# A change to a kernel

A Trainium2 kernel in Tile. Each change is traced through the code before it is run; then its result is given, and at the end why.

## The inputs

The reference program's inputs, by name, type and shape:

~~~text
x: float32 [4096, 256]
adj: float32 [4096, 4096]
L0_gnn_W: float32 [256, 256]
L0_gnn_b: float32 [256]
L0_gnn_a: float32 [8, 64]
L1_gnn_weight: float32 [256, 256]
L1_gnn_bias: float32 [256]
L2_gnn_W1: float32 [64, 256]
L2_gnn_W2: float32 [64, 64]
L2_gnn_W3: float32 [64, 256]
L2_gnn_U1: float32 [2, 256, 256]
L2_gnn_U2: float32 [2, 256, 256]
L2_gnn_ln_g: float32 [256]
L2_gnn_ln_b: float32 [256]
L3_gnn_W: float32 [512, 256]
L3_gnn_b: float32 [256]
~~~

## The kernel

This version passes the check below. Parts that the changes do not touch are left out, as marked.

~~~python
import math
from contextlib import ExitStack
import concourse.bass as bass
import concourse.tile as tile
from concourse import mybir
from concourse._compat import with_exitstack
from concourse.masks import make_identity
F32 = mybir.dt.float32
I32 = mybir.dt.int32
F32R = mybir.dt.float32r
BF16 = mybir.dt.bfloat16
FP8 = mybir.dt.float8e4
# ... lines 13 to 18 left out
PSUM = bass.MemoryType.PSUM
DRAM = bass.MemoryType.DRAM
P = 128
# ... lines 22 to 30 left out
TOPS = 40
# ... lines 32 to 36 left out
class Net:
# ... lines 38 to 40 left out
        self.N, self.D = self.x.shape
        self.NB = self.N // P
        assert self.D == 256 and self.N % 1024 == 0 and self.N <= 4096
        self.rows = lambda a: a.rearrange("(b p) d -> p b d", p=P)
    def constants(self):
        nc = self.nc
        pool = self.ctx.enter_context(self.tc.tile_pool(name="const", bufs=1))
        self.ident = pool.tile([P, P], F32, name="ident")
# ... lines 49 to 67 left out
    def layernorm(self, pool, dst, src, engine=None):
# ... lines 69 to 72 left out
    def transposed(self, psum, pool, src, name, bufs=2, out=None):
        nc = self.nc
        n = src.shape[1]
        if out is None:
            out = pool.tile([P, 2, n * P], F32, name=name, bufs=bufs)
        for c in range(2):
            ps = psum.tile([P, 512], F32, name="ps_tp")
            for q in range(n):
                nc.tensor.transpose(ps[:, q * P:(q + 1) * P], src[:, q, c * P:(c + 1) * P], self.ident)
            nc.scalar.copy(out[:, c, :], ps[:, :n * P])
        return out
# ... lines 84 to 92 left out
    def split(self, dst, src):
        self.nc.scalar.copy(dst[:, 0, :], src)
        self.nc.vector.tensor_sub(dst[:, 1, :], src, dst[:, 0, :].bitcast(F32))
    def open_x(self):
        pool = self.ctx.enter_context(self.tc.tile_pool(name="x", bufs=1, side="right"))
        self.X = pool.tile([P, self.NB, self.D], F32, name="X")
    def open_split(self):
        pool = self.ctx.enter_context(self.tc.tile_pool(name="split", bufs=1))
        self.XD = pool.tile([P, self.NB, 2, self.D], F32R, name="XD")
# ... lines 102 to 107 stand in the diff
        self.IT = min(1024, N)
        self.nad = pool.tile([N // self.IT, P, NB, self.IT], U8, name="nad")
        self.adjs = pool.tile([self.NB, P, self.NB, P], F32, name="adjs")
    def keep(self, pool, a, b, g, G=8):
        nc = self.nc
        to = self.adjs[b, :, g * G:(g + 1) * G, :]
        k = b - g * G
        if not 0 <= k < G:
            nc.sync.dma_start(to, a.bitcast(F32))
            return
        own = pool.tile([P, P], F32R, name="adj_own")
        nc.gpsimd.tensor_add(own, a[:, k, :].bitcast(F32), self.ident)
        nc.sync.dma_start(to[:, k, :], own.bitcast(F32))
        for part in (slice(0, k), slice(k + 1, G)):
            if part.start < part.stop:
                nc.sync.dma_start(to[:, part, :], a[:, part, :].bitcast(F32))
    def adj_product(self, pool, ps, b, rhs, bufs=3, G=4):
# ... lines 125 to 140 left out
    def adj_pieces(self, pool, nas, b, G=8):
        nc = self.nc
        at = b * P % self.IT
        if at == 0:
            nas[:] = self.bytes_of(pool, b)
        pieces = []
# ... lines 147 to 155 left out
    def layer0(self):
        nc, tc, NB, D, N = self.nc, self.tc, self.NB, self.D, self.N
        H, C = 8, 32
        C1 = C + 1
        IT = min(1024, N)
        Q = IT // P
        keep = self.ctx.enter_context(tc.tile_pool(name="l0k", bufs=1, space=DRAM))
        self.fits = keep.tile([1, 1], I32, name="fits")
        with ExitStack() as ctx:
            pool = ctx.enter_context(tc.tile_pool(name="l0", bufs=1))
            dram = ctx.enter_context(tc.tile_pool(name="l0d", bufs=1, space=DRAM))
# ... lines 167 to 182 left out
            X, xr = self.X, self.rows(self.x)
            gp = ctx.enter_context(tc.tile_pool(name="l0gm", bufs=1))
            work = ctx.enter_context(tc.tile_pool(name="l0w", bufs=2))
            psum = ctx.enter_context(tc.tile_pool(name="l0ps", bufs=2, space=PSUM))
# ... lines 187 to 262 left out
        with self.tc.If(self.nc.values_load(self.fits, min_val=0, max_val=1) == 0):
            self.general0()
    def factors0(self, wp, ps, both, nlc, fac):
        nc, NB = self.nc, self.NB
# ... lines 267 to 272 left out
        pt = ps.tile([P, 512], F32, name="ps_tp")
# ... lines 274 to 302 left out
    def sums0(self, both, nlc, fac, lpd, nad, zd, gmd, then):
        nc, tc, NB, D, N = self.nc, self.tc, self.NB, self.D, self.N
        H, C = 8, 32
        C1 = C + 1
        W = H * C1
        IT = min(1024, N)
        with ExitStack() as ctx:
            wp = ctx.enter_context(tc.tile_pool(name="l0a", bufs=1))
            work = ctx.enter_context(tc.tile_pool(name="l0aw", bufs=2))
            pre = ctx.enter_context(ExitStack())
            ps = pre.enter_context(tc.tile_pool(name="l0aps", bufs=1, space=PSUM))
# ... lines 314 to 329 left out
            src = wp.tile([P, NB, 2, 2, W], F32R, name="src")
# ... lines 331 to 346 left out
                xT = work.tile([P, 2, 2 * P], F32, name="xT")
# ... lines 348 to 388 left out
            psz = ctx.enter_context(tc.tile_pool(name="l0apz", bufs=4, space=PSUM))
# ... lines 390 to 405 left out
            G = 4
            for b in range(0, NB, 2):
                it, i = divmod(b * P, IT)
                pz = [psz.tile([P, 2, 512], F32, name="pz") for _ in range(2)]
# ... lines 410 to 440 left out
    def general0(self):
        nc, tc, NB, D, X = self.nc, self.tc, self.NB, self.D, self.X
        H, C = 8, 32
        C1 = C + 1
        IT = 512
        Q = IT // P
        G = min(8, NB)
        with ExitStack() as ctx:
# ... lines 449 to 457 left out
            with ExitStack() as pre:
                wp = pre.enter_context(tc.tile_pool(name="l0pre", bufs=1))
                ps = pre.enter_context(tc.tile_pool(name="l0ps", bufs=2, space=PSUM))
# ... lines 461 to 487 left out
            ep = ctx.enter_context(tc.tile_pool(name="l0e", bufs=2))
            ps_bc = ctx.enter_context(tc.tile_pool(name="l0bc", bufs=2, space=PSUM))
            ps_o = ctx.enter_context(tc.tile_pool(name="l0o", bufs=2, space=PSUM))
            ps_t = ctx.enter_context(tc.tile_pool(name="l0t", bufs=1, space=PSUM))
            ps_z = ctx.enter_context(tc.tile_pool(name="l0z", bufs=1, space=PSUM))
            with tc.For_i(0, NB, Q) as i0:
# ... lines 494 to 503 left out
                for q in range(Q):
                    pz = ps_z.tile([P, 512], F32, name="pz")
# ... lines 506 to 513 left out
                def largest(h):
# ... lines 515 to 522 left out
                    pt = ps_t.tile([P, 512], F32, name="pt")
# ... lines 524 to 544 left out
                def attend(h, bc, e0):
                    po = ps_o.tile([C1, IT], F32, name="po")
                    for g in range(NB // 2):
                        e1 = ep.tile([P, 2, IT], F32, name="e1", bufs=3)
                        e2 = ep.tile([P, 2, IT], F32, name="e2", bufs=2)
# ... lines 550 to 564 left out
                    pt = ps_t.tile([P, 512], F32, name="pt")
# ... lines 566 to 575 left out
                ahead = largest(0)
                for h in range(H):
                    now, ahead = ahead, (largest(h + 1) if h + 1 < H else None)
                    attend(h, *now)
                xs = X[:, bass.ds(i0, Q), :]
# ... lines 581 to 587 left out
    def layer1(self):
        nc, tc, NB, D, X = self.nc, self.tc, self.NB, self.D, self.X
        with self.ctx1 as ctx:
            pool, w1, bias, dg = self.pool1, self.weight1, self.bias1, self.diagr
            work = ctx.enter_context(tc.tile_pool(name="l1w", bufs=2))
            psum = ctx.enter_context(tc.tile_pool(name="l1ps", bufs=2, space=PSUM))
            XD = self.XD
            for g in range(NB // 4):
                xT = self.transposed(psum, work, X[:, 4 * g:4 * g + 4, :], "xT")
                for q in range(4):
# ... lines 598 to 601 left out
                    self.split(XD[:, 4 * g + q], ps[:, :D])
            pd = psum.tile([P, 512], F32, name="ps_sup")
            for jc in range(NB):
                nc.tensor.matmul(pd, dg[:, jc:jc + 1].to_broadcast([P, P]), XD[:, jc].rearrange("p s d -> p (s d)"),
                                 start=(jc == 0), stop=(jc == NB - 1))
            row = pool.tile([P, D], F32, name="row1")
            nc.vector.tensor_add(row, pd[:, :D], bias)
            nc.vector.tensor_add(row, row, pd[:, D:])
            nas = []
            ahead = self.adj_pieces(work, nas, 0)
            for b in range(NB):
                ps = psum.tile([P, 512], F32, name="ps_adj")
                now, ahead = ahead, None
                for g, a in enumerate(now):
                    self.keep(work, a, b, g)
                    for k in range(8):
                        jc = g * 8 + k
                        nc.tensor.matmul(ps, a[:, k, :], XD[:, jc].rearrange("p s d -> p (s d)"),
                                         start=(jc == 0), stop=(jc == NB - 1))
                if b + 1 < NB:
                    ahead = self.adj_pieces(work, nas, b + 1)
                xb = X[:, b:b + 1, :]
                nc.vector.tensor_add(xb[:, 0], xb[:, 0], ps[:, :D])
# ... lines 625 to 630 stand in the diff
        HALF = N // 2
        with ExitStack() as ctx:
            pool = ctx.enter_context(tc.tile_pool(name="l2", bufs=1))
            work = ctx.enter_context(tc.tile_pool(name="l2w", bufs=2))
            psum = ctx.enter_context(tc.tile_pool(name="l2ps", bufs=2, space=PSUM))
            ps1 = ctx.enter_context(tc.tile_pool(name="l2ps1", bufs=1, space=PSUM))
            dram = ctx.enter_context(tc.tile_pool(name="l2d", bufs=1, space=DRAM))
            xo = self.xo
            wt = pool.tile([P, 2, 2, D], F32, name="wt")
            wkq = pool.tile([P, 2, 2, A], F32, name="wkq")
            es = [pool.tile([P, 4096], F32, name=f"e{i}") for i in range(3)]
            pre = es[0]
# ... lines 643 to 648 left out
            for c in range(2):
                pt = psum.tile([P, 512], F32, name="ps_tp")
                nc.tensor.transpose(pt[:A, :P], aw1[:, c, :], self.ident)
                nc.scalar.copy(w1[:, c, :], pt[:A, :P])
            for c in range(2):
                pt = psum.tile([P, 512], F32, name="ps_tp")
# ... lines 655 to 657 left out
            affine = pool.tile([P, D], F32, name="affine")
# ... lines 659 to 666 left out
            kT = pool.tile([P, N], F32R, name="kT")
            consts = [math.log(math.sqrt(2 * math.pi) / N), *QUANTILE, -FEW, 0.5 * N, 14.0, 0.75, 0.5, 400.0, CENTRAL[1]]
# ... lines 669 to 677 left out
            above = pool.tile([P, NB], F32, name="above")
            cuts = pool.tile([P, NB], F32, name="cuts")
            hids = pool.tile([P, NB], F32, name="hids")
            ties = pool.tile([P, NB], F32, name="ties")
            M = N // 256
            T = N // 512
# ... lines 684 to 722 stand in the diff
                    for q in range(4):
                        nc.tensor.transpose(pr[:, q * A:(q + 1) * A], qs[:A, g * 512 + q * P:g * 512 + (q + 1) * P],
                                            self.ident[:A, :A])
                    nc.vector.tensor_copy(kr[:, 4 * g:4 * g + 4, :A],
# ... lines 727 to 733 stand in the diff
                nc.vector.tensor_copy(sums[:, 0], pm[A:A + 1, :A])
                nc.vector.tensor_scalar_mul(sums[:, 1], sums[:, 0], -1.0 / N / N)
                pc = psum.tile([P, 512], F32, name="ps_tp")
                nc.tensor.matmul(pc[:, :2 * A + 1], id2.rearrange("p s m -> p (s m)"), mom1, start=True, stop=True)
                nc.vector.tensor_copy(mom, pc[:, :2 * A + 1])
                for c in range(N // 1024):
                    cols = slice(c * 1024, (c + 1) * 1024)
                    kc = qs[:A, cols]
                    nc.vector.tensor_scalar(kc, kc, mom[:A, 2 * A:], None, op0=ALU.subtract)
                    nc.scalar.copy(kT[:A, cols], kc)
                    nc.vector.tensor_sub(kT[A:, cols], kc, kT[:A, cols].bitcast(F32))
                pc = psum.tile([P, 512], F32, name="ps_tp")
                nc.tensor.matmul(pc[:A, :A], sums[:, 0], sums[:, 1], start=True, stop=True)
                nc.vector.tensor_add(mom1[:, A:2 * A], mom1[:, A:2 * A], pc[:A, :A])
# ... lines 748 to 754 stand in the diff
                    for q in range(4):
                        b = 4 * g + q
                        nc.tensor.matmul(pg[:, q * P:(q + 1) * P], qs[A:, b * P:(b + 1) * P], mom[A:, :P],
                                         start=True, stop=True)
                    pg = pg.rearrange("p (q m) -> p q m", q=4)
                    t = qg[:, g % 4 * 256:g % 4 * 256 + 256].rearrange("p (q m) -> p q m", q=4)
                    nc.scalar.copy(t, pg[:, :, :A])
                    nc.vector.tensor_mul(t, t, pg[:, :, A:])
                    nc.vector.tensor_reduce(hvar[:, 4 * g:4 * g + 4], t, AX.X, ALU.add)
# ... lines 764 to 775 left out
            def product(q, out, **exp):
                e2 = out.rearrange("p (c n) -> p c n", n=1024)
                for c in range(HALF // 512):
                    pl = psum.tile([P, 2, 512], F32, name="ps_logit", bufs=2)
# ... lines 780 to 783 left out
                    to = e2[:, c]
# ... lines 785 to 808 left out
            def guessed(step, b):
                above = ABOVE[step]
                e = es[b % 3][:, :N]
                Z = Zs[:, b:b + 1]
# ... lines 813 to 854 left out
                if b < 2:
                    for k in range(4):
                        rest(k)
                    junk = work.tile([P, N], BF16, name="v", bufs=1)
                    nc.vector.scalar_tensor_tensor(junk, e, c1, e, op0=ALU.is_ge, op1=ALU.mult, accum_out=S1)
                else:
                    fs = small("fs", 4)
                    for s in range(2):
                        for i, f in ((0, AF.Relu), (2, AF.Sign)):
# ... lines 864 to 867 left out
                            yield
# ... lines 869 to 874 left out
                fma(c2, S1, ri, w)
                if step == 0:
                    return c2, low, far, thr
                c, gw, sq, lows = (small(n, bufs=2) for n in ("c3", "gw", "sq", "lows"))
# ... lines 879 to 884 stand in the diff
                nc.scalar.mul(gw, gw, ic)
                nc.scalar.activation(sq, gw, AF.Square)
                nc.scalar.mul(gw, gw, ic)
                fma(sq, sq, 1.0, cs[:, 11:12])
                nc.scalar.mul(sq, sq, ri)
                nc.scalar.mul(lows, c, 0.3)
                return c, lows, far, thr, S1, gw, sq
            def nucleus(step, b, c, low, far, thr, S1=None, gw=None, sq=None):
                e = es[b % 3][:, :N]
                Z = Zs[:, b:b + 1]
# ... lines 895 to 940 left out
                kept = small("kept", TOPS, 1)
                nc.vector.tensor_scalar(kept, bef[:, :TOPS], thr, None, op0=ALU.is_lt)
                nc.vector.scalar_tensor_tensor(tmp, top, cut, kept, op0=ALU.is_equal, op1=ALU.mult, accum_out=K)
                r = small("inv", bufs=3)
                nc.vector.tensor_mul(tmp, kept, bef[:, 1:])
                nc.vector.tensor_reduce(r, tmp, AX.X, ALU.max)
                nc.vector.scalar_tensor_tensor(r, Z, 1e-12, r, op0=ALU.mult, op1=ALU.max)
# ... lines 948 to 951 left out
                nc.vector.tensor_reduce(nxt, tmp, AX.X, ALU.min)
                nc.vector.tensor_tensor(nxt, nxt, hi, ALU.min)
                nc.vector.tensor_scalar(rest, cand, cut, None, op0=ALU.is_equal)
                with nc.allow_low_precision(reason="counts up to 16"):
                    nc.vector.tensor_reduce(tin[:, b, :], rest.rearrange("p (j k) -> p j k", k=16), AX.X, ALU.add)
                nc.vector.tensor_tensor_scan(tto[:, b, :], ones.to_broadcast([P, T]), tin[:, b, :], 0.0,
                                             op0=ALU.mult, op1=ALU.add)
                edge = small("edge", T)
                nc.vector.tensor_scalar(edge, tto[:, b, :], K, nxt, op0=ALU.is_gt, op1=ALU.mult)
                nc.vector.tensor_scalar(edge, edge, cut, None, op0=ALU.max)
                yield
                for j in range(T):
# ... lines 964 to 984 stand in the diff
                nc.vector.tensor_scalar(tmp, Zs, 1e30, None, op0=ALU.is_lt)
                nc.vector.scalar_tensor_tensor(ok, Zs, 1e-20, tmp, op0=ALU.is_gt, op1=ALU.mult)
                nc.vector.scalar_tensor_tensor(ok, cuts, 0.0, ok, op0=ALU.is_gt, op1=ALU.mult)
                nc.vector.tensor_tensor(tmp, hids, cuts, ALU.is_lt)
                nc.vector.tensor_mul(ok, ok, tmp)
                nc.vector.tensor_scalar_mul(tmp, Zs, TOP_P)
                nc.vector.tensor_tensor(tmp, above, tmp, ALU.is_lt)
                nc.vector.tensor_mul(ok, ok, tmp)
                nc.vector.tensor_sub(tto, tto, ties.unsqueeze(2).to_broadcast([P, NB, T]))
                nc.vector.tensor_sub(tin, tto, tin)
                flat = lambda t: t.rearrange("p b m -> p (b m)")
                nc.vector.tensor_scalar(flat(tto), flat(tto), 0.0, None, op0=ALU.is_gt)
                nc.vector.scalar_tensor_tensor(flat(tto), flat(tin), 0.0, flat(tto), op0=ALU.is_lt, op1=ALU.mult)
                nc.vector.tensor_reduce(tmp, tto, AX.X, ALU.max)
                nc.vector.scalar_tensor_tensor(ok, tmp, 0.0, ok, op0=ALU.is_equal, op1=ALU.mult)
                pt = psum.tile([P, 512], F32, name="ps_tp")
                nc.tensor.transpose(pt[:NB, :P], ok, self.ident)
                each = work.tile([NB, 1], F32, name="each", bufs=1)
                nc.vector.tensor_reduce(each, pt[:NB, :P], AX.X, ALU.min)
                pt = psum.tile([P, 512], F32, name="ps_tp")
                nc.tensor.transpose(pt[:1, :NB], each, self.ident[:NB, :NB])
                row = work.tile([1, NB + 1], I32, name="row", bufs=1)
                nc.vector.tensor_copy(row[:, :NB], pt[:1, :NB])
                nc.vector.tensor_reduce(row[:, NB:], pt[:1, :NB], AX.X, ALU.min)
                nc.sync.dma_start(rowd, row)
                return rowd
            def exact_scores(b, e=None):
                q = work.tile([P, 2, P], F32R, name="q", bufs=2)
                nc.sync.dma_start(q.bitcast(F32), qd[:, :, bass.ds(b * P, P)])
                if e is None:
                    e = es[(NB - 2) % 3][:, :N]
                whole(product(q, e))
                nb = work.tile([P, 1], F32, name="nb", bufs=1)
                nc.vector.tensor_reduce(nb, e, AX.X, ALU.max)
                nc.vector.tensor_scalar(nb, nb, -1.0, LOG_LIFT, op0=ALU.mult, op1=ALU.add)
                Z = work.tile([P, 1], F32, name="Z", bufs=1)
                nc.scalar.activation(e, e, AF.Exp, bias=nb, accum_out=Z)
                return e, Z
            def exact_nucleus(e, Z):
                CH = 1024
                thr = work.tile([P, 1], F32, name="thr", bufs=1)
                nc.vector.tensor_scalar_mul(thr, Z, TOP_P)
                junk = work.tile([P, N], BF16, name="v", bufs=1)
                t, cand = start[:, 0:1], start[:, 1:2]
                for bit in range(FREE_BITS - 1, -1, -1):
                    S = work.tile([P, 1], F32, name="S", bufs=1)
                    nc.vector.scalar_tensor_tensor(junk, e, cand.bitcast(F32), e, op0=ALU.is_ge, op1=ALU.mult,
                                                   accum_out=S)
                    ok = work.tile([P, 1], I32, name="ok", bufs=1)
                    nc.vector.tensor_tensor(ok, S, thr, ALU.is_ge)
                    t2 = work.tile([P, 1], I32, name="t2", bufs=3)
                    nc.vector.scalar_tensor_tensor(t2, ok, bit, t, op0=ALU.logical_shift_left, op1=ALU.bitwise_or)
                    t = t2
                    if bit:
                        cand = work.tile([P, 1], I32, name="candb")
                        nc.vector.tensor_single_scalar(cand, t, 1 << (bit - 1), op=ALU.bitwise_or)
                tf = t.bitcast(F32)
                S = work.tile([P, 1], F32, name="S", bufs=1)
                nc.vector.scalar_tensor_tensor(junk, e, tf, e, op0=ALU.is_gt, op1=ALU.mult, accum_out=S)
                lim = work.tile([P, 2], F32, name="lim", bufs=1)
                nc.vector.reciprocal(lim[:, 1:2], tf)
                nc.vector.tensor_sub(lim[:, 0:1], thr, S)
                nc.vector.tensor_mul(lim[:, 0:1], lim[:, 0:1], lim[:, 1:2])
                nc.vector.tensor_scalar_mul(lim[:, 1:2], tf, -1.0)
                sums = work.tile([P, N // CH], F32, name="sums", bufs=1)
                before = -1.0
                for c in range(N // CH):
                    ec = e[:, c * CH:(c + 1) * CH]
                    two = work.tile([P, 2, CH], F32, name="v", bufs=1)
                    eq, cnt = two[:, 0, :], two[:, 1, :]
                    nc.vector.tensor_scalar(eq, ec, tf, None, op0=ALU.is_equal)
                    nc.vector.tensor_tensor_scan(cnt, ones.to_broadcast([P, CH]), eq, before, op0=ALU.mult, op1=ALU.add)
                    last = work.tile([P, 1], F32, name="last", bufs=1)
                    nc.vector.tensor_copy(last, cnt[:, CH - 1:CH])
                    before = last
                    nc.vector.scalar_tensor_tensor(eq, cnt, lim[:, 0:1], eq, op0=ALU.is_ge, op1=ALU.mult)
                    nc.vector.scalar_tensor_tensor(ec, ec, tf, ec, op0=ALU.is_ge, op1=ALU.mult)
                    nc.vector.scalar_tensor_tensor(ec, eq, lim[:, 1:2], ec, op0=ALU.mult, op1=ALU.add,
                                                   accum_out=sums[:, c:c + 1])
                r = work.tile([P, 1], F32, name="r", bufs=1)
                nc.vector.tensor_reduce(r, sums, AX.X, ALU.add)
                nc.vector.scalar_tensor_tensor(r, Z, 1e-12, r, op0=ALU.mult, op1=ALU.max)
                nc.vector.reciprocal(r, r)
                return r
            def turn(e, g):
                pt = psum.tile([P, 512], F32, name="ps_tp")
                for k in range(4):
                    jc = 4 * g + k
                    nc.tensor.transpose(pt[:, k * P:(k + 1) * P], e[:, jc * P:(jc + 1) * P], self.ident)
                aT = work.tile([P, 512], F32, name="aT", bufs=2)
                nc.scalar.copy(aT, pt)
                return aT
            def gather(pa, aT, g):
                for k in range(4):
                    jc = 4 * g + k
                    nc.tensor.matmul(pa[:, :D], aT[:, k * P:(k + 1) * P], X[:, jc, :],
                                     start=(jc == 0), stop=(jc == NB - 1))
            def attention(e):
                pa = ps1.tile([P, 512], F32, name="ps_a")
                for g in range(NB // 4):
                    gather(pa, turn(e, g), g)
                return pa
            def diffusion(step, b):
# ... lines 1088 to 1099 stand in the diff
                nc.scalar.mul(dif, pr[:, D:], rdeg[:, at(b)])
                nc.vector.scalar_tensor_tensor(dif, pr[:, :D], rdeg[:, at(b)], dif, op0=ALU.mult, op1=ALU.add)
                yield
# ... lines 1103 to 1109 stand in the diff
                yield
                nc.scalar.dma_start(xfd[b], part.bitcast(F32))
            def result(steps):
                try:
                    next(steps)
                except StopIteration as end:
                    return end.value
            def whole(steps):
                while True:
                    try:
                        next(steps)
                    except StopIteration as end:
                        return end.value
            def turned(src, ps):
                for c in range(2):
                    nc.tensor.transpose(ps[:, c * P:(c + 1) * P], src[:, c * P:(c + 1) * P], self.ident)
                xT = work.tile([P, 2, P], F32, name="xT")
                nc.scalar.copy(xT.rearrange("p c i -> p (c i)"), ps[:, :2 * P])
                return xT
            def weighted(xT, pz):
                for c in range(2):
                    nc.tensor.matmul(pz, xT[:, c, :], wt[:, c].rearrange("p k m -> p (k m)"),
                                     start=(c == 0), stop=(c == 1))
                return pz
# ... lines 1134 to 1161 stand in the diff
                nc.gpsimd.tensor_mul(hb, hb, affine)
                nc.gpsimd.tensor_add(hb, hb, xb[:, 1])
                yield
                self.layernorm(work, h, h, nc.gpsimd)
                yield
# ... lines 1167 to 1211 stand in the diff
                        edge = nucleus(step, b + 1, *guess)
                        if ahead:
                            score, guessing = scores(b + 2, q), guessed(step, b + 2)
                        beside = diffusion(step, b + 1)
                        close, kept = None, None
                        for s in range(8):
                            if s == 0:
                                if b:
                                    if step == 0:
                                        store(b - 1, pa, rs.pop(b - 1))
                                    else:
                                        close = closing(b - 1, pa, rs.pop(b - 1), bases.pop(b - 1))
                                        next(close)
                                difs = diffused(b, pr, xb)
                                next(difs)
                                pa = ps1.tile([P, 512], F32, name="ps_a")
                            if s < 2 and ahead:
                                next(score)
                                next(score)
                                if s == 1:
                                    next(score, None)
                            if step == 1 and b - 2 in done:
                                if s == 2:
                                    pl = psum.tile([P, 2, 512], F32, name="ps_logit", bufs=2)
                                    xT = turned(done[b - 2][:, 0], pl[:, 0])
                                elif s == 3:
                                    pz = weighted(xT, pl[:, 1])
                            for _ in range(pieces[s]):
                                next(beside)
# ... lines 1241 to 1246 stand in the diff
                                    done[b - 1] = v
                            if step == 0:
                                if s == 2:
# ... lines 1250 to 1263 stand in the diff
                            if s < 6:
                                v = result(edge)
                                if v is not None:
                                    rs[b + 1] = v
                            if s < 6:
# ... lines 1269 to 1295 stand in the diff
        G = 8
        with ExitStack() as ctx:
            pool = ctx.enter_context(tc.tile_pool(name="l3", bufs=1))
            work = ctx.enter_context(tc.tile_pool(name="l3w", bufs=2))
            psum = ctx.enter_context(tc.tile_pool(name="l3ps", bufs=4, space=PSUM))
# ... lines 1301 to 1304 left out
            out = self.rows(self.out)
            nas = []
            def product(ps, a, jc):
                nc.tensor.matmul(ps, a[jc // G][:, jc % G, :], self.XD[:, jc].rearrange("p s d -> p (s d)"),
                                 start=(jc == 0), stop=(jc == NB - 1))
            def products(b):
                ps = psum.tile([P, 512], F32, name="ps_adj")
                a = pieces.pop(b)
# ... lines 1313 to 1315 left out
            def close(b, ps, a, done=False):
                if not done:
# ... lines 1318 to 1330 left out
            pieces = {b: self.adj_pieces(work, nas, b) for b in range(2)}
# ... lines 1332 to 1389 left out
~~~

## The check

Each version is built for the chip and then run in the instruction-level simulator with its race detector on. The run must end, and the outputs must be finite and agree with the reference within bounds. A version can fail by a data race, a semaphore race, a deadlock, NaN or inf, wrong values, a read of memory that it has not written, or a refusal by the build. The simulator fills memory that was never written with NaN and refuses most reads of bytes that still belong to an earlier tile. Tile gives a tile its slot at its first write; tiles of one tag take their slots in the order in which the code first writes them, while other ready work may be reordered; a deadlock over slots is found when the kernel is built. The race detector takes semaphore waits and drains, with what follows from them, as order. Queue order serves between TensorE's matmuls and transposes, except in the row-tile case below; on another engine it does not order a compute instruction's write after an earlier compute instruction's read, whatever the distance. It also counts as data races, when nothing orders them, two engines on one PSUM bank and 32-partition quadrant, reads included; two matmuls from different row tiles of one tiling mode into one bank and quadrant; and two Pool instructions in which different Q7 cores both read or both write the same 16 partitions, the cores being counted from each operand's start partition. A wait on an engine's compute instruction covers its earlier compute instructions. Most reads of SBUF or PSUM bytes last written under another tensor's name are refused, padding included.

## Change 1, to the kernel above

~~~diff
--- before.py
+++ after.py
@@ -102,6 +102,7 @@
     def out_space(self):
         pool = self.ctx.enter_context(self.tc.tile_pool(name="xos", bufs=1, space=DRAM))
         self.xo = pool.tile([self.NB, P, 2, self.D], F32, name="xo")
+        self.xd = pool.tile([self.NB, P, 2, self.D], F32, name="xd")
     def adj_space(self):
         N, NB = self.N, self.NB
         pool = self.ctx.enter_context(self.tc.tile_pool(name="adjs", bufs=1, space=DRAM))
@@ -625,6 +626,7 @@
                 nc.vector.tensor_add(xb[:, 0], xb[:, 0], ps[:, D:])
                 nc.vector.tensor_add(xb[:, 0], xb[:, 0], row)
                 self.layernorm(work, xb, xb)
+                nc.gpsimd.dma_start(self.xd[b, :, 0, :], xb[:, 0])
     def layer2(self):
         nc, tc, NB, D, X, N = self.nc, self.tc, self.NB, self.D, self.X, self.N
         A = 64
@@ -684,39 +686,48 @@
             tin = pool.tile([P, NB, T], BF16, name="tin")
             tto = pool.tile([P, NB, T], BF16, name="tto")
             qd = dram.tile([P, 2, N], F32, name="qd")
-            xd = dram.tile([NB, P, 2, D], F32, name="xd")
+            xd = self.xd
             pd = dram.tile([NB, P, D], F32, name="pd")
             xad = dram.tile([NB, P, D], F32, name="xad")
             xfd = dram.tile([NB, P, 2, D], F32, name="xfd")
+            xtd = dram.tile([NB, P, 2, D], F32, name="xtd")
             rowd = dram.tile([1, NB + 1], I32, name="rowd")
             XD = self.XD
-            for b in range(NB):
-                nc.scalar.dma_start(xd[b, :, 0, :], X[:, b, :])
             def at(b):
                 return bass.ds(b, 1)
-            def keys(src):
-                ws, qg, qs = es
+            def held(step, b, n):
+                src = X if step else es[1].rearrange("p (b d) -> p b d", d=D)
+                b = b if step else b % 16
+                return src[:, b:b + n, :].rearrange("p q (c m) -> p q c m", c=2)
+            def keys(step, src):
+                ws, _, qs = es
                 kr = ws[:, 0:NB * (A + 1)].rearrange("p (b m) -> p b m", m=A + 1)
                 kept = work.tile([P, 2048], F32, name="v", bufs=1)
                 mom = kept[:, :2 * A + 1]
                 mom1 = kept[:A, 136:265]
                 id2 = kept[:A, 272:400].rearrange("p (s m) -> p s m", s=2)
                 sums = kept[A:A + 1, 400:528].rearrange("p (s m) -> p s m", s=2)
+                qps = [t[A:, c:c + 1024].rearrange("p (s m) -> p s m", s=2) for t, c in ((kept, 1024), (ws, 3072))]
                 for s in range(2):
                     nc.vector.tensor_copy(id2[:, s, :], self.ident[:A, :A])
                 nc.vector.tensor_copy(mom1[:, :A], self.ident[:A, :A])
                 nc.vector.memset(kr[:, :, A:A + 1], 1.0)
                 for g in range(NB // 4):
-                    xT = qg[:, g % 2 * 1024:g % 2 * 1024 + 1024].rearrange("p (c m) -> p c m", c=2)
-                    self.transposed(psum, work, src[:, 4 * g:4 * g + 4, :], None, out=xT)
+                    yield
+                    xT = held(step, 4 * g, 4)
+                    pl = psum.tile([P, 2, 512], F32, name="ps_logit", bufs=2)
+                    for c in range(2):
+                        for q in range(4):
+                            nc.tensor.transpose(pl[:, c, q * P:(q + 1) * P], src[:, 4 * g + q, c * P:(c + 1) * P], self.ident)
+                    nc.scalar.copy(xT.rearrange("p q c m -> p c q m"), pl.rearrange("p c (q m) -> p c q m", q=4))
                     cols = slice(g * 512, (g + 1) * 512)
                     pk = psum.tile([P, 512], F32, name="ps_tp")
                     for c in range(2):
-                        nc.tensor.matmul(pk, wkq[:, c].rearrange("p t m -> p (t m)"), xT[:, c, :],
+                        nc.tensor.matmul(pk, wkq[:, c].rearrange("p t m -> p (t m)"), xT[:, :, c, :],
                                          start=(c == 0), stop=(c == 1))
                     nc.vector.tensor_copy(qs[:A, cols], pk[:A, :])
                     nc.scalar.copy(qs[A:, cols], pk[A:, :])
-                    qp = qg[A:, 2048 + g % 2 * 1024:2048 + g % 2 * 1024 + 1024].rearrange("p (s m) -> p s m", s=2)
+                    qp = qps[g % 2]
                     nc.scalar.copy(qp[:, 0].bitcast(F32R), pk[A:, :])
                     nc.vector.tensor_sub(qp[:, 1].bitcast(F32R), qs[A:, cols], qp[:, 0])
                     pr = psum.tile([P, 512], F32, name="ps_tp")
@@ -727,7 +738,7 @@
                                           pr[:, :4 * A].rearrange("p (q m) -> p q m", q=4))
                     for t in range(2):
                         nc.sync.dma_start(qd[t * A:(t + 1) * A, :, cols], qp)
-                pm = ps1.tile([P, 512], F32, name="ps_a")
+                pm = ps1.tile([P, 512], F32, name="ps_r")
                 for b in range(NB):
                     nc.tensor.matmul(pm[:A + 1, :A + 1], kr[:, b, :], kr[:, b, :], start=(b == 0), stop=(b == NB - 1))
                 nc.vector.tensor_scalar_mul(mom1[:, A:], pm[:A, :A + 1], 1.0 / N)
@@ -748,7 +759,7 @@
                 pc = psum.tile([P, 512], F32, name="ps_tp")
                 nc.tensor.matmul(pc[:, :A], id2.rearrange("p s m -> p (s m)"), mom1[:, A:2 * A], start=True, stop=True)
                 nc.vector.tensor_copy(mom[:, A:2 * A], pc[:, :A])
-                return mom, qs, qg
+                return mom, qs, kept[:, 1024:]
             def spreads(step, mom, qs, qg):
                 for g in range(NB // 4):
                     pg = psum.tile([P, 512], F32, name="ps_tp")
@@ -879,6 +890,7 @@
                 ic = small("ic")
                 fma(c, low, -1.0, c2, AF.Relu)
                 fma(c, c, 1.0, low)
+                yield
                 nc.scalar.activation(ic, c, AF.Ln)
                 nc.scalar.activation(ic, ic, AF.Exp, scale=-1.0)
                 fma(gw, S1, 1.0, nthr)
@@ -964,21 +976,36 @@
                     ec = e[:, j * 512:(j + 1) * 512]
                     nc.vector.scalar_tensor_tensor(ec, ec, edge[:, j:j + 1], ec, op0=ALU.is_ge, op1=ALU.mult)
                 return r
-            def mend(step, e, r):
-                row = settled()
+            def reload(src, a, b):
+                for k in range(a, b, 4):
+                    to = min(k + 4, b)
+                    nc.sync.dma_start(XD[:, k:to].bitcast(F32), src[k:to].rearrange("b p s d -> p b s d"))
+            def mend(step, row, e, r, h=None):
+                n = NB - 1 - step
                 with tc.If(nc.values_load(row[:, NB:], min_val=0, max_val=1) == 0):
-                    with tc.For_i(0, NB - 1, 1) as b:
+                    if step == 1:
+                        reload(xfd, 0, NB)
+                    with tc.For_i(0, n, 1) as b:
                         with tc.If(nc.values_load(row[:, at(b)], min_val=0, max_val=1) == 0):
                             e2, Z = exact_scores(b)
                             r2 = exact_nucleus(e2, Z)
                             if step == 1:
-                                xb = whole(diffused(b, whole(diffusion(step, b)), base(step, b)))
+                                v = work.tile([P, 2048], F32, name="v", bufs=1)
+                                xb = base(step, b, v[:, :2 * D].rearrange("p (s d) -> p s d", s=2))
+                                xb = whole(diffused(b, whole(diffusion(step, b)), xb))
                                 finish(b, whole(closing(b, attention(e2), r2, xb)))
                             else:
                                 store(b, attention(e2), r2)
+                    if step == 1:
+                        with tc.If(nc.values_load(row[:, n:NB - 1], min_val=0, max_val=1) == 0):
+                            e2, Z = exact_scores(n)
+                            r2 = exact_nucleus(e2, Z)
+                            nc.scalar.mul(h[:, 0], attention(e2)[:, :D], r2)
                     with tc.If(nc.values_load(row[:, NB - 1:NB], min_val=0, max_val=1) == 0):
                         e2, Z = exact_scores(NB - 1, e)
                         nc.vector.tensor_copy(r, exact_nucleus(e2, Z))
+                    if step == 1:
+                        reload(xtd, 0, HELD)
             def settled():
                 ok = work.tile([P, NB], F32, name="okay", bufs=1)
                 tmp = work.tile([P, NB], F32, name="okt", bufs=1)
@@ -1088,12 +1115,13 @@
                 pr = ps1.tile([P, 512], F32, name="ps_r")
                 yield from self.adj_product(work, pr, b, lambda jc: XD[:, jc])
                 return pr
-            def base(step, b):
-                xb = work.tile([P, 2, D], F32, name="xb", bufs=2)
+            def base(step, b, xb=None):
+                if xb is None:
+                    xb = work.tile([P, 2, D], F32, name="xb", bufs=2)
                 if step == 0:
-                    nc.sync.dma_start(xb[:, 0], pd[b])
+                    nc.scalar.dma_start(xb[:, 0], pd[b])
                 else:
-                    nc.sync.dma_start(xb, xd[at(b)].rearrange("o p s d -> (o p) s d"))
+                    nc.scalar.dma_start(xb, xd[at(b)].rearrange("o p s d -> (o p) s d"))
                 return xb
             def diffused(b, pr, xb):
                 dif = work.tile([P, D], F32, name="dif", bufs=1)
@@ -1103,7 +1131,7 @@
                 nc.gpsimd.tensor_add(xb[:, 0], xb[:, 0], dif)
                 return xb
             def keep(b, xb):
-                part = work.tile([P, 2, D], F32R, name="part", bufs=1)
+                part = work.tile([P, 2, D], F32, name="part", bufs=1).bitcast(F32R)
                 nc.scalar.copy(part[:, 0], xb[:, 0])
                 yield
                 nc.vector.tensor_sub(part[:, 1], xb[:, 0], part[:, 0].bitcast(F32))
@@ -1134,28 +1162,49 @@
             def bank():
                 return psum.tile([P, 512], F32, name="ps_tp")
             def project(step, b):
-                pz = weighted(turned(X[:, b, :], bank()), bank())
+                two = slice(b, b + 2)
+                rows = lambda t: t.rearrange("b p d -> p b d")
+                pl = psum.tile([P, 2, 512], F32, name="ps_logit", bufs=2)
+                if step == 0 and b < 16:
+                    pt = bank()
+                    for q in range(2):
+                        for c in range(2):
+                            nc.tensor.transpose(pt[:, (2 * q + c) * P:(2 * q + c + 1) * P],
+                                                X[:, b + q, c * P:(c + 1) * P], self.ident)
+                    xT = work.tile([P, 512], F32, name="aT", bufs=2)
+                    nc.scalar.copy(xT, pt)
+                    xT = xT.rearrange("p (q c m) -> p q c m", q=2, c=2)
+                else:
+                    xT = held(step, b, 2)
+                for q in range(2):
+                    for c in range(2):
+                        nc.tensor.matmul(pl[:, q, :], xT[:, q, c, :], wt[:, c].rearrange("p k m -> p (k m)"),
+                                         start=(c == 0), stop=(c == 1))
                 xb = work.tile([P, 2, D], F32, name="xb", bufs=2)
                 if step == 0:
-                    self.split(XD[:, b], pz[:, :D])
-                    nc.scalar.copy(xb[:, 0], pz[:, D:])
-                    nc.scalar.dma_start(pd[b], xb[:, 0])
-                    nc.gpsimd.tensor_add(xb[:, 1], X[:, b, :], affine)
-                    nc.scalar.dma_start(xd[b, :, 1, :], xb[:, 1])
+                    nc.scalar.copy(XD[:, two, 0, :], pl[:, :, :D])
+                    nc.scalar.copy(xb, pl[:, :, D:])
+                    nc.vector.tensor_sub(XD[:, two, 1, :], pl[:, :, :D], XD[:, two, 0, :].bitcast(F32))
+                    nc.scalar.dma_start(rows(pd[two]), xb)
+                    xs = work.tile([P, 2, D], F32, name="part", bufs=1)
+                    nc.gpsimd.tensor_add(xs, X[:, two, :], affine.unsqueeze(1).to_broadcast([P, 2, D]))
+                    nc.gpsimd.dma_start(rows(xd[two, :, 1, :]), xs)
                 else:
-                    nc.sync.dma_start(xb[:, 1], xd[b, :, 0, :])
-                    nc.scalar.copy(X[:, b, :], pz[:, :D])
-                    nc.scalar.copy(xb[:, 0], pz[:, D:])
-                    nc.gpsimd.tensor_add(xb[:, 0], xb[:, 0], xb[:, 1])
-                    nc.scalar.dma_start(xd[b, :, 0, :], xb[:, 0])
+                    nc.sync.dma_start(xb, rows(xd[two, :, 0, :]))
+                    nc.scalar.copy(X[:, two, :], pl[:, :, :D])
+                    nc.vector.tensor_add(xb, xb, pl[:, :, D:])
+                    nc.scalar.dma_start(rows(xd[two, :, 0, :]), xb)
             def store(b, pa, r):
                 h = work.tile([P, 1, D], F32, name="h", bufs=3)
                 nc.scalar.mul(h[:, 0], pa[:, :D], r)
                 nc.scalar.dma_start(xad[at(b)].rearrange("o p d -> (o p) d"), h[:, 0])
-            def closing(b, pa, r, xb):
+            def closing(b, pa, r, xb, hand=None):
                 h = work.tile([P, 1, D], F32, name="h", bufs=3)
                 hb = h[:, 0]
                 nc.scalar.mul(hb, pa[:, :D], r)
+                if hand:
+                    hand(h)
+                    yield
                 nc.gpsimd.tensor_add(hb, hb, xb[:, 0])
                 yield
                 self.layernorm(work, h, h, nc.gpsimd)
@@ -1167,45 +1216,47 @@
                 nc.scalar.dma_start(xo[at(b), :, 0].rearrange("o p d -> (o p) d"), hb)
                 return h
             def ahead3(b, h, pz, last=False):
-                if last:
-                    self.split(XD[:, b], pz[:, D:])
-                else:
-                    part = work.tile([P, 2, D], F32R, name="part", bufs=1)
-                    self.split(part, pz[:, D:])
+                part = XD[:, b] if last else work.tile([P, 2, D], F32, name="part", bufs=1).bitcast(F32R)
+                nc.scalar.copy(part[:, 0], pz[:, D:])
                 nc.scalar.copy(h[:, 0], pz[:, :D])
+                nc.vector.tensor_sub(part[:, 1], pz[:, D:], part[:, 0].bitcast(F32))
                 yield
                 if not last:
-                    nc.scalar.dma_start(xfd[at(b)].rearrange("o p s d -> (o p) s d"), part.bitcast(F32))
+                    nc.scalar.dma_start(xtd[at(b)].rearrange("o p s d -> (o p) s d"), part.bitcast(F32))
                 nc.scalar.dma_start(xo[at(b), :, 1].rearrange("o p d -> (o p) d"), h[:, 0])
             def finish(b, h, last=False):
                 whole(ahead3(b, h, weighted(turned(h[:, 0], bank()), bank()), last))
-            for step in range(2):
-                if step == 1:
-                    for b in range(0, NB, 4):
-                        nc.sync.dma_start(X[:, b:b + 4, :], xad[b:b + 4].rearrange("b p d -> p b d"))
+            HELD = NB // 2
+            def weights(step):
                 ut = (self.u1t, self.u2t)[step]
                 for i in range(2):
                     nc.scalar.dma_start(wt[:, :, i], ut[1 - i].rearrange("(c p) m -> p c m", p=P))
                 nc.scalar.dma_start(affine, row_broadcast((self.ln_b, self.ln_g)[step], D))
+            weights(0)
+            for step in range(2):
                 nc.scalar.preload_act_table_set("natural_log_exp_and_others")
-                found = keys(X)
+                if step == 0:
+                    found = keys(0, X)
+                found = whole(found)
                 whole(scores(0, queries(0)))
                 spreads(step, *found)
                 guess = whole(guessed(step, 0))
                 rs = {0: whole(nucleus(step, 0, *guess))}
-                for b in range(NB):
-                    if b == NB // 4:
+                for b in range(0, NB, 2):
+                    if b == 16:
                         whole(scores(1, queries(1)))
                         guess = whole(guessed(step, 1))
-                    project(step, b)
-                if step == 1:
+                    project(step, (b + 16) % NB)
+                if step == 0:
+                    weights(1)
+                else:
                     for k in range(2):
                         nc.scalar.dma_start(wt[:, :, k], self.w3[k * D:(k + 1) * D].rearrange("(c p) m -> p c m", p=P))
                 pr = whole(diffusion(step, 0))
                 aTs = [turn(es[0], g) for g in range(2)]
                 q, xb = queries(2), base(step, 0)
                 bases, pa, done = {}, None, {}
-                pieces = (0, 0, 2, 1, 2, 1, 2, 0) if step == 0 else (0, 0, 2, 1, 2, 2, 1, 0)
+                pieces = (0, 0, 2, 1, 2, 1, 2, 0) if step == 0 else (0, 0, 2, 1, 1, 2, 1, 1)
                 with tc.manual_schedule(engines={ET.PE, ET.Activation, ET.DVE, ET.Pool}):
                     for b in range(NB - 1):
                         ahead = b + 2 < NB
@@ -1241,6 +1292,9 @@
                             gather(pa, aTs.pop(0), s)
                             if s == 0:
                                 bases[b] = result(difs)
+                            if s == 3 and step == 1 and b - 2 in done:
+                                kept = ahead3(b - 2, done.pop(b - 2), pz)
+                                next(kept)
                             if s in (1, 3, 7) and close:
                                 v = result(close)
                                 if s == 7:
@@ -1250,14 +1304,11 @@
                                     kept = keep(b, bases.pop(b))
                                 if s in (2, 4, 6):
                                     result(kept)
-                            if s == 3 and step == 1 and b - 2 in done:
-                                kept = ahead3(b - 2, done.pop(b - 2), pz)
-                                next(kept)
                             if s == 6 and step == 1 and kept:
                                 whole(kept)
                             if s == 2 and ahead and b + 3 < NB:
                                 q = queries(b + 3)
-                            if s == 4:
+                            if s == 6:
                                 xb = base(step, b + 1)
                             if s >= 2 and ahead:
                                 guess = result(guessing)
@@ -1269,27 +1320,49 @@
                                 aTs.append(turn(es[b % 3], s + 2))
                             elif b + 2 < NB:
                                 aTs.append(turn(es[(b + 1) % 3], s - 6))
+                        if ahead and guess is None:
+                            guess = result(guessing)
                         pr = result(beside)
+                    row = settled()
                 b = NB - 1
                 r = rs.pop(b)
+                reload((xfd, xtd)[step], 0, HELD)
                 if step == 0:
                     store(b - 1, pa, rs.pop(b - 1))
+                    h = None
                 else:
-                    done[b - 1] = whole(closing(b - 1, pa, rs.pop(b - 1), bases.pop(b - 1)))
-                    for k in (b - 2, b - 1):
-                        finish(k, done.pop(k))
+                    hand = []
+                    close = closing(b - 1, pa, rs.pop(b - 1), bases.pop(b - 1), hand.append)
+                    next(close)
+                    h, = hand
+                    finish(b - 2, done.pop(b - 2))
                 xb = whole(diffused(b, pr, xb))
                 if step == 0:
                     whole(keep(b, xb))
-                mend(step, es[b % 3][:, :N], r)
-                n = NB - step
-                for k in range(0, n, 4):
-                    to = min(k + 4, n)
-                    nc.sync.dma_start(XD[:, k:to].bitcast(F32), xfd[k:to].rearrange("b p s d -> p b s d"))
-                pa = attention(es[b % 3])
+                mend(step, row, es[b % 3][:, :N], r, h)
+                pa = ps1.tile([P, 512], F32, name="ps_a")
+                aTs = [turn(es[b % 3], 0)]
                 if step == 0:
-                    store(b, pa, r)
+                    found = keys(1, X)
+                    next(found)
                 else:
+                    reload(xtd, HELD, NB - 2)
+                for g in range(8):
+                    if g < 7:
+                        aTs.append(turn(es[b % 3], g + 1))
+                    gather(pa, aTs.pop(0), g)
+                    if step == 0:
+                        to = min(4 * g + 4, NB - 1)
+                        nc.sync.dma_start(X[:, 4 * g:to, :], xad[4 * g:to].rearrange("b p d -> p b d"))
+                        if g > 1:
+                            next(found)
+                    elif g == 4:
+                        finish(b - 1, whole(close))
+                if step == 0:
+                    nc.scalar.mul(X[:, b, :], pa[:, :D], r)
+                    reload(xfd, HELD, NB)
+                else:
+                    reload(xtd, NB - 2, NB - 1)
                     finish(b, whole(closing(b, pa, r, xb)), True)
     def layer3(self):
         nc, tc, NB, D = self.nc, self.tc, self.NB, self.D
~~~

### Trace

1. Hunks in order.
- `out_space` gains DRAM tile `self.xd`; `layer1` writes `self.xd[b, :, 0, :]` from X.
- `held` and generator `keys(step, src)`: transposed blocks stay in es[1] (step 0) or in X (step 1). `qps` moves to `kept` and `ws`, and pm moves to tag ps_r.
- `guessed` gets one more yield. `mend` takes row and h, with a new case for block 30. `reload` and `xtd` are new.
- `base` takes an optional buffer and moves to the scalar queue. Tag "part" becomes F32 with a bitcast.
- `project` does two blocks through ps_logit. `closing` gets `hand`, and `ahead3` writes xtd.
- The main loop moves `base` to s == 6, changes `pieces` and moves `settled`. The tail overlaps attention with `keys(1)`.

2. Shapes. `gather` in `for g in range(8)` covers jc 0..31, so N = 4096, NB = 32 and HELD = 16. Constants 16 and 8 fit that size only; the assert also admits smaller N, but es is 4096 wide. The check uses N = 4096: x is [4096, 256].

3. `self.xd` must exist before layer1. The call of `out_space` is not printed, so that ordering cannot be read here. Content: `self.layernorm(work, xb, xb)` then the DMA of `xb[:, 0]` stores the final X, which is what the removed copy loop stored. Project at step 0 fills half 1 for all 32 blocks, so `base` at step 1 reads two written halves.

4. Does es[1] lose transposes before use at step 0? Keys writes blocks 0..15 at g = 0..3, then 16..31 over them at g = 4..7 (`b % 16`). Project runs `(b + 16) % NB`: b = 0..14 takes blocks 16..31 from es[1], while b = 16..30 takes 0..15 and transposes X anew. `scores(1, ...)`, which writes es[1], is called at b == 16, after block pair 30,31 was read. That order is exact.

5. Step 1 keeps transposes in X itself. Transposes of `src[:, 4 * g + q, ...]` fill pl and one ACT copy writes the same X blocks back; the data dependence through pl orders it. Project reads `held(1, b, 2)` into pl, then `nc.scalar.copy(X[:, two, :], pl[:, :, :D])`. Every block is read transposed exactly once before that overwrite.

6. Operands. pl is [P, 2, 512], two banks, and each matmul writes one. `tensor_sub(XD[:, two, 1, :], pl..., XD[...])` has one PSUM input, and so does `tensor_add(xb, xb, pl[:, :, D:])`. The Pool add reads X and affine, both SBUF. The matmul rhs `xT[:, :, c, :]` is [P, 4, 128] for a [P, 512] output: 512 elements, and each later dim steps along the partition. The Trainium skill does not say how the builder compares shapes of unequal rank; the counts agree.

7. Regions of keys. kr takes 32·65 = 2080 columns of es[0], and `qps[1]` uses 3072..4095. In kept, sums ends at 528 and `qps[0]` uses 1024..2047. Spreads gets `kept[:, 1024:]` and writes t in `g % 4 * 256`, at most 1024 columns, before reading it. All are disjoint.

8. Tail of step 0, b = 31. e is es[1]; keys(1) uses es[0] and es[2]. Block 30's es[0] has been turned already, and mend's scratch es[0] is past. The first `next(found)` stops at the yield before g = 0. Loop trip 0: gather reads X 0..3, then X 0..3 is loaded from xad. Trip 2: keys group 0 uses X 0..3. Trip 7: X 28..30 load and group 5 runs. Then `nc.scalar.mul(X[:, b, :], pa[:, :D], r)` fills block 31, and `whole(found)` does groups 6 and 7. xad[30] comes from `store(b - 1, ...)`, before mend. Block 31 of xad is neither written nor read.

9. PSUM in that tail: pa holds ps_a while keys would need ps_a for pm. The hunk puts pm in ps_r, whose last reader is `diffused(b, pr, xb)`, and pm is reached only after pa is scaled anyway. Banks: ps_tp 2, ps_logit 4, ps_a 1, ps_r 1, in all 8.

10. XD at step 0: after the last `result(beside)` nobody reads the old XD, since mend at step 0 only stores. `reload(xfd, 0, 16)` and later `reload(xfd, 16, 32)` follow `whole(keep(b, xb))`, so xfd[31] is written before its read.

11. XD at step 1: xtd[0..15] reload, then 16..29 after `finish(b - 2)`, then 30 after `finish(b - 1, whole(close))` at g == 4, then `finish(b, ..., True)` writes XD[:, 31]. Does mend find diffusion inputs overwritten? It starts with `reload(xfd, 0, NB)`, and xfd is no longer overwritten at step 1 since ahead3 goes to xtd. It ends with `reload(xtd, 0, HELD)`. Complete.

12. Block 30 in mend: For_i covers 0..29 (n = 30). h comes from `hand(h)`, before xb is added, so `nc.scalar.mul(h[:, 0], attention(e2)[:, :D], r2)` replaces the right value.

13. Slots in the tail. xb has two slots: bases[30], held by the paused close, and xb of 31. A third tile in mend would wait for ever; `base(step, b, v[...])` takes a slice of "v" instead. h has three: h30, mend's own, and later h31. ps_a is free because `next(close)` has read pa.

14. xb in the scheduled loop: base(b+1) at s == 6 needs bases[b-1] released. Close runs at s = 0, 1, 3, 7; its add of `xb[:, 1]` precedes the yield reached at s == 1, so the slot is free. At step 0 the earlier xb is spent by keep, at s = 6 at the latest for older blocks. ACT queues the load late, and the reader is in the next trip.

15. Generators. Guessing advances at s = 2..7, six times. Step 0 returns before the new yield, so its count is unchanged. Step 1 needs a seventh, given by `if guess is None: guess = result(guessing)`. The `pieces` of both steps sum to 8, as before, and `result(beside)` follows.

16. `settled` now runs in the scheduled region after nucleus(31) ended within s < 6; cuts, hids and ties are written by then. `weights(1)` comes after project, and step 0 no longer needs wt or affine. pl's bank in ahead3: ACT copy, ACT copy, DVE sub; dependences on the bank are serialised by the framework, so the collision the Trainium skill describes for two engines on one bank and quadrant does not occur.

17. Weighing: no fault found in printed lines. The riskiest new access is the in-place use of X by keys(1) beside step 0's gather; the load placed after `gather(pa, aTs.pop(0), g)` and the lag `if g > 1` close it. Open points are the unseen call of `out_space` and the unequal matmul ranks. The forecast is that the version passes.

Verdict before the run: it passes the check (chance of passing: 75 in 100).

### Result

The version passed the check. It also gave the right result on a Trainium2 chip.

## Why change 1 passed

A near version deadlocked:

~~~text
DeadlockException: Deadlock detected!
Tile xb_45169 (needed by I-44792, BassTileConditionalBlock from kernel.py::983) is waiting for a slot of tag 'xb' (without tag= or offset=, a tile's tag is its name) of pool 'l2w' (bufs=2); all of that tag's slots are held by xb_44425, xb_44714.
If the tiles on a line above must be live at the same time, raise bufs= for their tag or give some of them another tag.
  line 1445, in kernel: with tile.TileContext(nc) as tc:
~~~

From that version to this one (the hunks that bear on the fault; 7 others are left out):

~~~diff
--- before.py
+++ after.py
@@ -989,5 +991,7 @@
                             r2 = exact_nucleus(e2, Z)
                             if step == 1:
-                                xb = whole(diffused(b, whole(diffusion(step, b)), base(step, b)))
+                                v = work.tile([P, 2048], F32, name="v", bufs=1)
+                                xb = base(step, b, v[:, :2 * D].rearrange("p (s d) -> p s d", s=2))
+                                xb = whole(diffused(b, whole(diffusion(step, b)), xb))
                                 finish(b, whole(closing(b, attention(e2), r2, xb)))
                             else:
@@ -1112,6 +1116,7 @@
                 yield from self.adj_product(work, pr, b, lambda jc: XD[:, jc])
                 return pr
-            def base(step, b):
-                xb = work.tile([P, 2, D], F32, name="xb", bufs=2)
+            def base(step, b, xb=None):
+                if xb is None:
+                    xb = work.tile([P, 2, D], F32, name="xb", bufs=2)
                 if step == 0:
                     nc.scalar.dma_start(xb[:, 0], pd[b])
~~~

The place where it could most easily have broken is tag `xb` of pool `l2w`, with `bufs=2`, while `mend` is built at step 1. Two tiles are still live there. One is the `xb` of block 30, popped from `bases` into the `close` that is paused after `hand(h)` and still has to add `xb[:, 0]` and `xb[:, 1]`. The other is the `xb` of block 31, which the final `closing(b, pa, r, xb)` reads. Both are needed after `mend`, so neither can be released first.

The near version called `base(step, b)` inside `mend`, which takes a third `xb`. Its message says just that: a `BassTileConditionalBlock` waits for a slot of `xb`, held by `xb_44425` and `xb_44714`. These are likely blocks 30 and 31; the message does not name the blocks.

This version passes `v[:, :2 * D]` to `base`, and `if xb is None` skips the allocation. Tag `v` has one slot, and `exact_nucleus` is finished with it by then, so the slice waits for nothing lasting.

The rule, shown by the message: a tile waits while all slots of its tag are held, and here the holders outlive the waiter. The kernel before change 1 ran `closing` for block 30 to its end with `whole` before `mend`, so only one `xb` was live there.

The trace in hindsight. Step 13 decided it: it counted block 30, block 31 and a third tile, and closed the wait by the slice of "v".

Three side claims are false. Step 7, "All are disjoint": `qps[0]` and the `kept[:, 1024:]` given to `spreads` are the same columns 1024..2047, on partitions 64 to 127; tracked dependences order them. Step 5, "read transposed exactly once": twice, by the `pk` matmul in `keys` and by `project`. Step 10, that both reloads of `xfd` follow `whole(keep(b, xb))`: `reload((xfd, xtd)[step], 0, HELD)` stands before it; only `reload(xfd, HELD, NB)`, the one that reads `xfd[31]`, follows it, so the conclusion holds.

Step 17 ranked the in-place X as riskiest, while the near version broke at `xb`, when it was built. Step 3 rested on left-out lines, as did the count of yields behind step 15. The pass settles the doubts about `out_space` being called early enough and about the matmul ranks.

To carry over. When a change pauses a generator across a block that allocates from the same tag, count the tiles still to be read after that block, plus the block's own, against `bufs`.
